# A change to a kernel

A Trainium2 kernel in raw Bass. Each change is traced through the code before it is run; then its result is given, and at the end why.

## The inputs

The reference program's inputs, by name, type and shape:

~~~text
x: float32 [4, 512, 128]
ctx_1024: float32 [4, 77, 128]
L0_ffn_gate_w: float32 [128, 8]
L0_ffn_bias: float32 [8]
L0_ffn_up_w: float32 [8, 128, 512]
L0_ffn_up_b: float32 [8, 512]
L0_ffn_down_w: float32 [8, 512, 128]
L0_ffn_down_b: float32 [8, 128]
L0_ffn_sw_up: float32 [128, 512]
L0_ffn_sb_up: float32 [512]
L0_ffn_sw_down: float32 [512, 128]
L0_ffn_sb_down: float32 [128]
~~~

## The kernel

This version passes the check below. Parts that the changes do not touch are left out, as marked.

~~~python
from contextlib import ExitStack
import concourse.bass as bass
from concourse import mybir
F32 = mybir.dt.float32
F16 = mybir.dt.float16
BF16 = mybir.dt.bfloat16
U32 = mybir.dt.uint32
ALU = mybir.AluOpType
ACT = mybir.ActivationFunctionType
AX_X = mybir.AxisListType.X
P = 128
B, S, H = 4, 512, 128
SMALL = 77
TILES = B * S // P
TPB = S // P
BLOCKS = 16
W = S // BLOCKS
STEPS = SMALL + BLOCKS - 1
LANES = B * BLOCKS
DIST_BOUNDS = 0, 4, 16, 40, STEPS
PAIRS = 2 * (W + 1)
SHIP_BOUNDS = 0, 40, 62, 86, STEPS
PER = 3
QS = -(-(SMALL + 1) // PER)
ABOVE = PER * QS - SMALL
GROUP = 32
READ_BOUNDS = 0, *((s - BLOCKS + ABOVE + 1) // PER for s in SHIP_BOUNDS[2:-1]), QS
LOW = 4 * S
LAG = 14
TERMS = 3
POOL_TILES = 0, 2, 2, 1
PAD = BLOCKS - 1
PITCH = B * S
DRAM_ROWS = SMALL + 2 * PAD + (B - 1) * BLOCKS
CHOICE_PITCH = 2 * PITCH
D_PIECES = 11
BIG = 1e30
EPS = 1e-5
E, TOP = 8, 2
I = 4 * H
NCH = I // P
SLOTS = 2
Y_SLOTS = 4
HALVES = 2
ET = 2 * P
PARTS = ET // P
TILES_EACH = B * S // ET
EXPERT_TILES = (TOP * B * S + E * (ET - 1)) // ET
LOADED_TILES = -(-EXPERT_TILES // SLOTS) * SLOTS
ROUNDS = LOADED_TILES // SLOTS
WSCALE = 256.0
OUT_SCALE = 0.1
def build(nc, x, ctx_in, gate_w, gate_b, up_w, up_b, down_w, down_b, sw_up, sb_up, sw_down, sb_down, out):
    with ExitStack() as stack:
        def sb(name, shape, dt=F32):
            return stack.enter_context(nc.sbuf_tensor(name, shape, dt))
        def sem(name):
            return stack.enter_context(nc.semaphore(name))
        banks = [stack.enter_context(nc.psum_tensor(f"bank{i}", [P, 512], F32)) for i in range(8)]
        arena_a = sb("arena_a", [P, STEPS * (W + 1)])
        arena_b = sb("arena_b", [P, max((STEPS + 1) * (W + 1), (B - 1) * NCH * S // 2)])
        arena_c = sb("arena_c", [P, STEPS * (W + 1)])
        arena_d = sb("arena_d", [P, STEPS * PAIRS])
        dsk = arena_a[0:LANES, :].rearrange("l (s w) -> l s w", w=W + 1)
        cost = arena_b[0:LANES, 0:(STEPS + 1) * (W + 1)].rearrange(
            "l (s w) -> l s w", w=W + 1)
        best = arena_c[0:LANES, :].rearrange("l (s w) -> l s w", w=W + 1)
        arena_f = sb("arena_f", [P, STEPS * PAIRS])
        arena_g = sb("arena_g", [P, (STEPS + 1) * PAIRS])
        choice = arena_f[0:LANES, 0:STEPS * W].bitcast(F16).rearrange("l (s a w) -> l s a w", a=2, w=W)
        goes_left, goes_diag = choice[:, :, 0, :], choice[:, :, 1, :]
        row_plane = arena_f[:, 3 * B * S // 2:3 * B * S // 2 + PER * S].bitcast(F16)
        row_choice = row_plane.rearrange("p (t k a c) -> p t k a c", t=PER, a=2, c=W)
        edge = sb("edge", [LANES, 2])
        ends = sb("ends", [LANES, B])
        end_lane = sb("end_lane", [LANES, 1])
        big = sb("big", [PAD, S])
        x_sb = sb("x_sb", [P, TILES, H])
        ctx_sb = sb("ctx_sb", [SMALL, B, H])
        ident = sb("ident", [P, P])
        ones = sb("ones", [P, SMALL])
        scale_up = sb("scale_up", [P, P])
        minus_one = sb("minus_one", [P, P], F16)
        eps = sb("eps", [P, 1])
        stats = sb("stats", [P, TILES, 6])
        mv = sb("mv", [P, TILES, 2])
        sd = sb("sd", [P, TILES])
        rstd = sb("rstd", [P, TILES])
        shift = sb("shift", [P, TILES])
        row_and_place = sb("row_and_place", [P, TILES, H + 2])
        y = row_and_place[:, :, 0:H]
        yT = arena_f[:, 0:B * S].rearrange("p (b s) -> p b s", s=S)
        ysqT = arena_f[:, B * S:2 * B * S].rearrange("p (b s) -> p b s", s=S)
        ctxm2T = sb("ctxm2T", [P, B, SMALL])
        ctxsq = sb("ctxsq", [SMALL, H])
        aa = sb("aa", [SMALL, B])
        dist = sb("dist", [SMALL, B, S])
        on_path = dist[:, 0:2, :].rearrange("p b s -> p (b s)").bitcast(BF16).rearrange("p (b s) -> p b s", s=S)
        held = dist[:, 2:4, :].rearrange("p b s -> p (b s)").bitcast(F16).rearrange("p (b s) -> p b s", s=S)
        x2 = sb("x2", [P, TILES, H])
        def piece(n):
            return arena_d[:, n * I:(n + 1) * I] if n < D_PIECES else arena_g[:, (n - D_PIECES) * I:(n - D_PIECES + 1) * I]
        exits = arena_b[:, 0:PER * S].bitcast(F16).rearrange("p (k s) -> p k s", k=PER)
        def halves(arena, first, n=1):
            return arena[:, first * S // 2:(first + n) * S // 2].bitcast(F16)
# ... lines 106 to 130 left out
        up_bias = sb("up_bias", [P, E + 1, NCH])
        tile_bias = sb("tile_bias", [P, EXPERT_TILES, NCH])
        down_b_all = sb("down_b_all", [E + 1, H])
        same_token = sb("same_token", [P, TILES, E])
# ... lines 135 to 148 left out
        thresholds = sb("thresholds", [P, TILES_EACH])
        tile_no = sb("tile_no", [P, EXPERT_TILES])
        running = sb("running", [P, E, TILES])
        offset = sb("offset", [P, E, TILES])
# ... lines 153 to 157 left out
        slot = sb("slot", [P, TOP * TILES], U32)
        past = sb("past", [P, EXPERT_TILES, E])
        started = sb("started", [P, EXPERT_TILES, E])
        tile_expert_f = sb("tile_expert_f", [1, EXPERT_TILES])
        tile_expert = sb("tile_expert", [1, EXPERT_TILES], U32)
        yT_hi = arena_a[:, 0:TILES * P // 2].bitcast(F16)
        yT_lo = arena_a[:, TILES * P // 2:TILES * P].bitcast(F16)
        by_token = arena_b[:, 0:TILES * H], arena_c[:, 0:TILES * H]
        accT = arena_d[:, 0:B * S]
        gatesT = ysqT[0:E + 1, :, :].rearrange("e b s -> e (b s)")
        def within(arena, start, shape, dt=F32):
            n = 1
            for m in shape:
                n *= m
            n = n // 2 if dt == F16 else n
            view = arena[:, start:start + n]
            view = view.bitcast(F16) if dt == F16 else view
            names = " ".join("abc"[:len(shape)])
            sizes = dict(zip("abc", shape))
            return view.rearrange(f"p ({names}) -> p {names}", **sizes), start + n
        x_flat = x_sb[:].rearrange("p n d -> p (n d)")
        total, at = within(x_flat, 0, (2, TPB, H))
        result, at = within(x_flat, at, (2, TPB, H))
        hid, at = within(arena_f, 0, (SLOTS, HALVES, I * PARTS // HALVES))
        hid_hi, at = within(arena_d, TILES * H, (SLOTS, HALVES, I * PARTS // HALVES), F16)
        shared_hi = [within(arena_b, b * NCH * S // 2, (NCH, S), F16)[0] for b in range(B - 1)]
        shared_hi.append(within(arena_f, 2 * B * S, (NCH, S), F16)[0])
        y_row, at = within(arena_d, at, (Y_SLOTS, PARTS, H))
        xT_hi, at = within(arena_d, at, (SLOTS, ET), F16)
        S_LAST = at
        xT_lo, at = within(arena_a, TILES * P, (SLOTS, ET), F16)
        hid_lo, at = within(arena_g, 0, (SLOTS, HALVES, I * PARTS // HALVES), F16)
        shared_g, at = within(arena_g, at, (2, S))
        shared_lo = []
        for b in range(B - 1):
            half, at = within(arena_g, at, (NCH, S), F16)
            shared_lo.append(half)
        shared_lo.append(within(arena_d, S_LAST, (NCH, S), F16)[0])
        x_row, at = within(arena_g, at, (SLOTS, PARTS, H + 2))
        row_and_place2, at = within(arena_c, 0, (TILES, H + 2))
        weight = row_and_place[:, :, H + 1], row_and_place2[:, :, H + 1]
        padding = sb("padding", [P, H + 2])
        result_weight = sb("result_weight", [P, EXPERT_TILES * PARTS])
        result_place = sb("result_place", [P, EXPERT_TILES * PARTS], U32)
        peak = sb("peak", [P, B, TPB])
        peak_eps = sb("peak_eps", [P, B, TPB])
        inv_peak = sb("inv_peak", [P, B, TPB])
        dist_dram = nc.dram_tensor("dist_dram", (DRAM_ROWS, PITCH), F32, kind="Internal")
        choice_dram = nc.dram_tensor("choice_dram", (DRAM_ROWS, CHOICE_PITCH), F16, kind="Internal")
        sorted_dram = nc.dram_tensor("sorted_dram", (LOADED_TILES * ET, H + 2), F32, kind="Internal")
        expert_dram = nc.dram_tensor("expert_dram", (TOP * B * S, H), F32, kind="Internal")
        x_in = [sem(f"x_in{b}") for b in range(B)]
        ctx_ld = sem("ctx_ld")
        small_ld = sem("small_ld")
        stage_ld = [sem(f"stage_ld{e}") for e in range(E + 1)]
        const_ready = sem("const_ready")
        pads_ready = sem("pads_ready")
        big_ready = sem("big_ready")
        ffn_const_ready = sem("ffn_const_ready")
        pool_step = sem("pool_step")
        stats_ready = sem("stats_ready")
        var_ready = sem("var_ready")
        sd_ready = sem("sd_ready")
        rstd_ready = sem("rstd_ready")
        y_ready = sem("y_ready")
        yT_in_psum = sem("yT_in_psum")
        yT_ready = sem("yT_ready")
        ctxT_in_psum = sem("ctxT_in_psum")
        ctxT_ready = sem("ctxT_ready")
        aa_ready = sem("aa_ready")
        d2_in_psum = sem("d2_in_psum")
        d2_ready = sem("d2_ready")
        dist_ready = sem("dist_ready")
        pad_out = sem("pad_out")
        dist_out = sem("dist_out")
        dsk_in = [sem(f"dsk_in{k}") for k in range(len(DIST_BOUNDS) - 1)]
        lanes_ready = sem("lanes_ready")
        inputs_ready = sem("inputs_ready")
        cost_ready = sem("cost_ready")
        rows_cleared = sem("rows_cleared")
        above_out = sem("above_out")
        walk_const_ready = sem("walk_const_ready")
        terms_ready = sem("terms_ready")
        term_in_psum = sem("term_in_psum")
        x_in_psum = sem("x_in_psum")
        stays_ready = sem("stays_ready")
        lowered_ready = sem("lowered_ready")
        table_step = sem("table_step")
        whole_exits_ready = sem("whole_exits_ready")
        part_exits_ready = sem("part_exits_ready")
        walked_by_act = sem("walked_by_act")
        walked_by_pool = sem("walked_by_pool")
        walked_by_pe = sem("walked_by_pe")
        met_step = sem("met_step")
        met_ready = sem("met_ready")
        bounds_in_psum = sem("bounds_in_psum")
        bounds_ready = sem("bounds_ready")
        held_ready = sem("held_ready")
# ... lines 256 to 294 left out
        second_rows = sem("second_rows")
        place_kept = sem("place_kept")
        x_row_in = [sem(f"x_row_in{k}") for k in range(SLOTS)]
        xT_in_psum = sem("xT_in_psum")
# ... lines 299 to 302 left out
        hid_hi_ready = sem("hid_hi_ready")
        hid_ready = sem("hid_ready")
        y_done = sem("y_done")
        y_row_ready = sem("y_row_ready")
        y_row_out = [sem(f"y_row_out{k}") for k in range(Y_SLOTS)]
# ... lines 308 to 325 left out
        UP_BANK = 0
        XT_BANKS = 4, 7
        S_DOWN_BANKS = 7, 5
        S_UP_BANKS = 6, 3
        Y_BANKS = 5, 6
        SPLIT_BANKS = 5, 6
        WALK_BANK = 4
        TERM_BANKS = 7, 4
        BOUNDS_BANK = 7
        def batch_tiles(b):
            return slice(b * TPB, (b + 1) * TPB)
        def group_list(g):
            return list(range(g * TPB, (g + 1) * TPB))
        def skewed(dram, s0, s1):
            return bass.AP(tensor=dram, offset=(PAD + s0 - (BLOCKS - 1)) * PITCH + B * S - W,
                           ap=[[PITCH - W, LANES], [PITCH, s1 - s0], [1, W]])
        def matrix_rows(dram, r0, r1, b0=0, b1=B, c0=0, c1=S):
            return bass.AP(tensor=dram, offset=(PAD + r0 + BLOCKS * b0) * PITCH + (B - 1 - b0) * S + c0,
                           ap=[[PITCH, r1 - r0], [BLOCKS * PITCH - S, b1 - b0], [1, c1 - c0]])
        def tiles_of_yT(v, g):
            return v.rearrange("p (t c) -> p t c", c=P)[:, batch_tiles(g), :]
        def skewed_choice(s0, s1):
            return bass.AP(tensor=choice_dram, offset=(PAD + s0 - (BLOCKS - 1)) * CHOICE_PITCH + CHOICE_PITCH - 2 * W,
                           ap=[[CHOICE_PITCH - 2 * W, LANES], [CHOICE_PITCH, s1 - s0], [1, 2 * W]])
        def choice_rows(b, q0, q1):
            return bass.AP(tensor=choice_dram,
                           offset=(PAD + PER * q0 - ABOVE + BLOCKS * b) * CHOICE_PITCH + (B - 1 - b) * 2 * S,
                           ap=[[PER * CHOICE_PITCH, q1 - q0], [CHOICE_PITCH, PER], [1, 2 * S]])
        above_first = bass.AP(tensor=choice_dram, offset=(PAD - ABOVE) * CHOICE_PITCH + (B - 1) * 2 * S,
                              ap=[[BLOCKS * CHOICE_PITCH - 2 * S, B], [CHOICE_PITCH, ABOVE], [1, 2 * S]])
        def read_rows(engine, k, batches):
            q0, q1 = READ_BOUNDS[k - 1], READ_BOUNDS[k]
            for b in batches:
                engine.dma_start(row_plane[b * GROUP + q0:b * GROUP + q1, :].rearrange("q (t c) -> q t c", t=PER),
                                 choice_rows(b, q0, q1)).then_inc(rows_in, 16)
        def summed(n):
            return banks[n // TPB][:, n % TPB * H:(n % TPB + 1) * H]
        def walk(engine, b, meet):
            at, kept, word = [slice(0, 1)], 0, slice(0, 1)
            for n in range(1, QS):
                q = QS - n
                bits = engine.value_load(exits[b * GROUP + q:b * GROUP + q + 1, 0, word].bitcast(mybir.dt.uint16))
                column = bits & (2 * S - 2)
                word = bass.ds(column, 1)
                at.append(bass.ds(column, 1))
                if n >= LAG:
                    if n == LAG:
                        engine.wait_ge(part_exits_ready, PER - 1)
                    last = meet(QS - 1 - kept, at[kept])
                    kept += 1
            while kept < QS:
                last = meet(QS - 1 - kept, at[kept])
                kept += 1
            return last
        block = stack.enter_context(nc.Block())
        @block.sync
        def _(sp):
            for b in range(B):
                sp.dma_start(x_sb[:, batch_tiles(b), :], x_tiles[b]).then_inc(x_in[b], 16)
            sp.wait_ge(big_ready, 1)
            for r0 in (-PAD, SMALL):
                sp.dma_start(matrix_rows(dist_dram, r0, r0 + PAD), big[:].unsqueeze(1).to_broadcast([PAD, B, S])
                             ).then_inc(pad_out, 16)
            for b in range(B):
                sp.wait_ge(dist_ready, b + 1)
                sp.dma_start(matrix_rows(dist_dram, 0, SMALL, b, b + 1), dist[:, b:b + 1, :]).then_inc(dist_out, 16)
            sp.wait_ge(pad_out, 16 * 2)
            sp.wait_ge(dist_out, 16 * B)
            for k, (s0, s1) in enumerate(zip(DIST_BOUNDS, DIST_BOUNDS[1:])):
                sp.dma_start(dsk[:, s0:s1, 1:W + 1], skewed(dist_dram, s0, s1)).then_inc(dsk_in[k], 16)
            sp.dma_start(bias_ld[0:E * NCH, :], up_b.rearrange("e (c p) -> (e c) p", p=P)).then_inc(small_ld, 16)
            sp.dma_start(bias_ld[E * NCH:(E + 1) * NCH, :], sb_up.rearrange("(c p) -> c p", p=P)
                         ).then_inc(small_ld, 16)
            sp.dma_start(gate_ld[:], gate_w).then_inc(small_ld, 16)
            sp.dma_start(gate_b_sb[:], gate_b.partition_broadcast(P)).then_inc(small_ld, 16)
            sp.dma_start(down_b_all[0:E, :], down_b).then_inc(small_ld, 16)
            sp.dma_start(down_b_all[E:E + 1, :], sb_down.rearrange("(a d) -> a d", a=1)).then_inc(small_ld, 16)
            for e in range(E + 1):
                sp.dma_start(piece(2 * e), up_w[e] if e < E else sw_up).then_inc(stage_ld[e], 16)
                sp.dma_start(piece(2 * e + 1).rearrange("p (c d) -> p c d", d=H),
                             (down_w[e] if e < E else sw_down).rearrange("(c p) d -> p c d", p=P)
                             ).then_inc(stage_ld[e], 16)
            sp.wait_ge(ffn_const_ready, 1)
            pads = sorted_dram.ap().rearrange("(j p) d -> p j d", p=P)
            sp.dma_start(pads, padding[:].unsqueeze(1).to_broadcast([P, LOADED_TILES * PARTS, H + 2])
                         ).then_inc(zeroed, 16)
            sp.wait_ge(rows_cleared, 1)
            sp.dma_start(above_first, row_plane[0:B, 0:ABOVE * 2 * S].rearrange("b (t c) -> b t c", t=ABOVE)
                         ).then_inc(above_out, 16)
            sp.wait_ge(above_out, 16)
            def ship(k):
                s0, s1 = SHIP_BOUNDS[k], SHIP_BOUNDS[k + 1]
                sp.wait_ge(compared, s1)
                sp.dma_start(skewed_choice(s0, s1), choice[:, s0:s1].rearrange("l s a w -> l s (a w)")
                             ).then_inc(choice_out[k], 16)
            ship(0)
            ship(1)
            sp.wait_ge(choice_out[0], 16)
            sp.wait_ge(choice_out[1], 16)
            read_rows(sp, 1, range(B))
            ship(2)
            ship(3)
            for k in (2, 3):
                sp.wait_ge(choice_out[k], 16)
                read_rows(sp, k, range(B // 2))
            def load(j, k):
                rows = sorted_dram.ap()[j * ET:(j + 1) * ET, :].rearrange("(p n) d -> p n d", n=PARTS)
                sp.dma_start(x_row[:, k], rows).then_inc(x_row_in[k], 16)
            sp.wait_ge(scattered, 16 * TOP * TILES)
            for k in range(SLOTS):
                load(k, k)
            for j in range(SLOTS, EXPERT_TILES):
                sp.wait_ge(xT_in_psum, j - SLOTS + 1)
                sp.wait_ge(place_kept, j - SLOTS + 1)
                load(j, j % SLOTS)
            for k in range(Y_SLOTS):
                sp.wait_ge(y_row_out[k], 16 * PARTS * len(range(k, EXPERT_TILES, Y_SLOTS)))
            for b in range(B):
                for k in range(TOP):
                    first = k * B * S + b * S
                    sp.dma_start(by_token[k][:, b * S:(b + 1) * S].rearrange("p (n d) -> p n d", d=H),
                                 expert_dram.ap()[first:first + S, :].rearrange("(n p) d -> p n d", p=P)
                                 ).then_inc(by_token_in[b], 16)
            for b in range(B):
                sp.wait_ge(result_ready, b + 1)
                if sum(POOL_TILES[:b + 1]):
                    sp.wait_ge(result_by_pool, sum(POOL_TILES[:b + 1]))
                sp.dma_start(out_tiles[b], result[:, b % 2, :, :]).then_inc(out_done[b % 2], 16)
            for i in range(2):
                sp.wait_ge(out_done[i], 16 * B // 2)
        @block.gpsimd
        def _(pool):
            pool.memset(ident[:], 0.0).then_inc(pool_step, 1)
# ... lines 459 to 492 left out
            pool.memset(gates[:, :, E], WSCALE)
            pool.memset(padding[:], 0.0)
            pool.memset(not_earlier[:], 0.0)
            pool.memset(scale_up[:], 0.0)
            pool.memset(minus_one[:], 0.0)
            pool.memset(ones16[:], 1.0)
            pool.memset(carry_on[:], 1.0)
            pool.iota(thresholds[:], pattern=[[ET, TILES_EACH]], base=0, channel_multiplier=0,
                      allow_small_or_imprecise_dtypes=True)
            pool.iota(row_and_place[:, :, H], pattern=[[P, TILES]], base=0, channel_multiplier=1,
                      allow_small_or_imprecise_dtypes=True)
            pool.iota(tile_no[:], pattern=[[1, EXPERT_TILES]], base=0, channel_multiplier=0,
                      allow_small_or_imprecise_dtypes=True).then_inc(pool_step, 1)
            pool.wait_ge(pool_step, 6)
            pool.memset(carry_on[:, :, 0], 0.0)
            pool.memset(same_token[:, :, 0], 0.0)
            pool.memset(padding[:, H:H + 1], float(TOP * B * S))
            pool.affine_select(out=not_earlier[:], in_=not_earlier[:], compare_op=ALU.is_ge, fill=-1.0, base=-1,
                               pattern=[[1, P]], channel_multiplier=-1).then_inc(ffn_const_ready, 1)
# ... lines 512 to 520 left out
            def meet(q, column):
                group = slice(GROUP, 2 * GROUP)
                return pool.tensor_copy(met_at[group, q, :].unsqueeze(2), exits[group, :, column])
            pool.wait_ge(rows_cleared, 1)
            pool.wait_ge(whole_exits_ready, 1)
# ... lines 526 to 534 left out
            for k, src in enumerate((row_and_place, row_and_place2)):
# ... lines 536 to 538 left out
                for t in range(TILES):
                    pool.indirect_dma_start(
                        out=sorted_dram.ap(), in_=src[:, t, :], in_offset=None,
                        out_offset=bass.IndirectOffsetOnAxis(ap=slot[:, k * TILES + t:k * TILES + t + 1], axis=0)
                    ).then_inc(scattered, 16)
            def keep_place(j):
                pool.wait_ge(x_row_in[j % SLOTS], 16 * (j // SLOTS + 1))
                pool.tensor_copy(result_weight[:, j * PARTS:(j + 1) * PARTS], x_row[:, j % SLOTS, :, H + 1])
                pool.tensor_copy(result_place[:, j * PARTS:(j + 1) * PARTS], x_row[:, j % SLOTS, :, H]
                                 ).then_inc(place_kept, 1)
            ahead = 2 * SLOTS
            for j in range(ahead):
                keep_place(j)
            for j in range(EXPERT_TILES):
                if j + ahead < EXPERT_TILES:
                    keep_place(j + ahead)
                pool.wait_ge(place_kept, j + 1)
                pool.wait_ge(y_row_ready, j + 1)
                for n in range(PARTS):
                    place_of = result_place[:, j * PARTS + n:j * PARTS + n + 1]
                    pool.indirect_dma_start(
                        out=expert_dram.ap(), in_=y_row[:, j % Y_SLOTS, n, :], in_offset=None,
# ... lines 561 to 576 left out
        def _(act):
# ... lines 578 to 624 left out
            def keep(to, row, a, scale, done):
                act.activation(to.rearrange("p (k c) -> p k c", c=W), row_choice[:, row, :, a, :], ACT.Copy, scale=scale
                               ).then_inc(done, 1)
# ... lines 628 to 632 left out
            def meet(q, column):
                group = slice(0, GROUP)
                return act.activation(met_at[group, q, :].unsqueeze(2), exits[group, :, column], ACT.Copy)
            act.wait_ge(whole_exits_ready, 1)
            walk(act, 0, meet).then_inc(walked_by_act, 1)
            def keep_sum(b):
                act.activation(x2[:, batch_tiles(b), :], banks[b][:].rearrange("p (n d) -> p n d", d=H), ACT.Copy
                               ).then_inc(x2_ready, 1)
            for g in range(TPB + 2):
                if g < TPB:
                    t = batch_tiles(g)
                    act.wait_ge(var2_ready, g + 1)
                    act.activation(sd[:, t], mv[:, t, 1], ACT.Sqrt, bias=eps[:]).then_inc(sd2_ready, 1)
                if 0 < g <= TPB:
                    act.wait_ge(shift_ready, g)
                    for t in group_list(g - 1):
                        last = act.activation(y[:, t, :], summed(t), ACT.Identity, bias=shift[:, t:t + 1],
                                              scale=rstd[:, t:t + 1])
                    last.then_inc(y2_ready, 1)
                if g == 1:
                    keep_sum(0)
                if g > 1:
                    act.wait_ge(y2T_in_psum, g - 1)
                    act.activation(tiles_of_yT(yT_hi, g - 2), banks[4 + g - 2][:].rearrange("p (b t) -> p b t", t=P),
                                   ACT.Copy).then_inc(y2T_hi_ready, 1)
            act.wait_ge(logits_ready, 1)
            act.activation(score[:], logits[:], ACT.Sigmoid).then_inc(score_ready, 1)
            for b in range(1, B):
                keep_sum(b)
            act.wait_ge(gatesT_in_psum, 1)
            for b in range(B):
                act.activation(gatesT[:, b * S:(b + 1) * S], banks[b][0:E + 1, :], ACT.Copy).then_inc(gatesT_ready, 1)
            def shared():
                def keep_down(b):
                    act.wait_ge(s_down_done, b + 1)
                    act.activation(accT[:, b * S:(b + 1) * S], banks[S_DOWN_BANKS[b % 2]][:], ACT.Copy
                                   ).then_inc(accT_ready, 1)
                for n in range(B * NCH):
                    act.wait_ge(s_up_done, n + 1)
                    if n >= 2:
                        act.wait_ge(s_hid_ready, n - 1)
                    act.activation(shared_g[:, n % 2, :], banks[S_UP_BANKS[n % 2]][:], ACT.Gelu,
                                   bias=up_bias[:, E, n % NCH:n % NCH + 1], scale=1.0 / WSCALE).then_inc(s_gelu_done, 1)
                    if n % NCH == NCH - 1 and n >= 3 * NCH - 1:
                        keep_down(n // NCH - 2)
                for b in range(B - 2, B):
                    keep_down(b)
            def x_high(j, k):
                act.wait_ge(xT_in_psum, j + 1)
                act.activation(xT_hi[:, k, :], banks[XT_BANKS[k]][:, 0:ET], ACT.Copy).then_inc(xT_hi_ready, 1)
            def gelu(j, k):
                for m in range(HALVES):
                    act.wait_ge(up_done, j * HALVES + (m + 1))
                    if j >= SLOTS:
                        act.wait_ge(hid_ready, (j - SLOTS) * HALVES + (m + 1))
                    for q in range(NCH // HALVES):
                        cols = slice(q * ET, (q + 1) * ET)
                        bias = tile_bias[:, j:j + 1, m * (NCH // HALVES) + q]
                        last = act.activation(hid[:, k, m, cols], banks[UP_BANK + HALVES * k + m][:, cols], ACT.Gelu,
                                              bias=bias, scale=1.0 / WSCALE)
                    last.then_inc(gelu_done, 1)
            def y_copy(j):
                act.wait_ge(y_done, j + 1)
                if j >= Y_SLOTS:
                    act.wait_ge(y_row_out[j % Y_SLOTS], j // Y_SLOTS * (16 * PARTS))
                for n in range(PARTS):
                    last = act.activation(y_row[:, j % Y_SLOTS, n], banks[Y_BANKS[j % SLOTS]][:, n * H:(n + 1) * H],
                                          ACT.Copy, scale=result_weight[:, j * PARTS + n:j * PARTS + n + 1])
                last.then_inc(y_row_ready, 1)
            shared()
            for j in range(SLOTS):
                x_high(j, j)
            act.wait_ge(tile_bias_ready, NCH)
            for j in range(EXPERT_TILES + SLOTS):
                if j >= SLOTS:
                    act.wait_ge(place_kept, j - SLOTS + 1)
                    y_copy(j - SLOTS)
                if j < EXPERT_TILES:
                    gelu(j, j % SLOTS)
                if j + SLOTS < EXPERT_TILES:
                    x_high(j + SLOTS, j % SLOTS)
            for b in range(B):
                if POOL_TILES[b]:
                    act.wait_ge(tail, 2 * b + 2)
                    if b >= 2:
                        act.wait_ge(out_done[b % 2], 16 * (b // 2))
                for n in range(TPB - POOL_TILES[b], TPB):
                    act.activation(result[:, b % 2, n, :], total[:, b % 2, n, :], ACT.Copy,
                                   scale=inv_peak[:, b, n:n + 1]).then_inc(scaled_by_act, 1)
        @block.tensor
        def _(pe):
            pe.wait_ge(const_ready, 1)
            pe.wait_ge(ctx_ld, 16)
            for b in range(B):
                mm = pe.transpose(banks[7][:, b * SMALL:(b + 1) * SMALL], ctx_sb[:, b, :], ident[0:SMALL, 0:SMALL])
            mm.then_inc(ctxT_in_psum, 1)
            for b in range(B + 1):
                if b < B:
                    for n in range(TPB):
                        pe.wait_ge(y_ready, b * TPB + n + 1)
                        mm = pe.transpose(banks[b][:, n * P:(n + 1) * P], y[:, b * TPB + n, :], ident[:])
                    mm.then_inc(yT_in_psum, 1)
                if b:
                    if b == 1:
                        pe.wait_ge(ctxT_ready, 1)
                    pe.wait_ge(yT_ready, 2 * b - 1)
                    pe.matmul(banks[3 + b][0:SMALL, :], ctxm2T[:, b - 1, :], yT[:, b - 1, :], start=True, stop=False)
                    pe.wait_ge(yT_ready, 2 * b)
                    pe.matmul(banks[3 + b][0:SMALL, :], ones[:], ysqT[:, b - 1, :], start=False, stop=True
                              ).then_inc(d2_in_psum, 1)
            pe.wait_ge(small_ld, 16 * 6)
            pe.transpose(banks[0][:, 0:(E + 1) * NCH], bias_ld[:], ident[0:(E + 1) * NCH, 0:(E + 1) * NCH]
                         ).then_inc(biasT_in_psum, 1)
            pe.wait_ge(split_const_ready, 1)
            pe.wait_ge(d2_ready, B)
            for n in range(2 * (E + 1)):
                hi = up_hi if n % 2 == 0 else down_hi
                o = banks[SPLIT_BANKS[n % 2]][:]
                pe.wait_ge(stage_ld[n // 2], 32)
                if n >= 2:
                    pe.wait_ge(halves_lo, n - 1)
                pe.matmul(o, scale_up[:], piece(n), start=True, stop=False)
                pe.wait_ge(halves_hi, n + 1)
                pe.matmul(o, minus_one[:], hi[:, n // 2 * I:(n // 2 + 1) * I], start=False, stop=True
# ... lines 757 to 769 left out
            def meet(q, column):
                return pe.matmul(banks[WALK_BANK][:, q * PER:(q + 1) * PER], minus_one[:], exits[:, :, column],
                                 start=True, stop=True)
# ... lines 773 to 784 left out
            for g in range(B):
                pe.wait_ge(on_path_ready, g + 1)
                for n in range(TPB):
                    for k in reversed(range(TERMS)):
                        mm = pe.matmul(summed(g * TPB + n), on_path[:, g, n * P:(n + 1) * P], ctx_terms[:, k, g, :],
                                       start=False, stop=n == TPB - 1 and k == 0)
                mm.then_inc(added_in_psum, 1)
            for g in range(TPB):
# ... lines 793 to 818 left out
            def three_passes(o, a_hi, a_lo, b_hi, b_lo, start, stop):
                pe.matmul(o, a_hi, b_hi, start=start, stop=False)
                pe.matmul(o, a_hi, b_lo, start=False, stop=False)
                return pe.matmul(o, a_lo, b_hi, start=False, stop=stop)
            def shared_up(b, c):
                n = b * NCH + c
                if n == 1:
                    pe.wait_ge(gatesT_ready, B)
                if n >= 2:
                    pe.wait_ge(s_gelu_done, n - 1)
                w = slice(E * I + c * P, E * I + (c + 1) * P)
                t = slice(b * S, (b + 1) * S)
                three_passes(banks[S_UP_BANKS[n % 2]][:], up_hi[:, w], up_lo[:, w], yT_hi[:, t], yT_lo[:, t],
                             True, True).then_inc(s_up_done, 1)
            def shared_down(b):
                pe.wait_ge(s_hid_ready, (b + 1) * NCH)
                if b >= 2:
                    pe.wait_ge(accT_ready, b - 1)
                o = banks[S_DOWN_BANKS[b % 2]][:]
                pe.matmul(o, down_b_all[:], gatesT[:, b * S:(b + 1) * S], start=True, stop=False)
                for c in range(NCH):
                    w = slice(E * I + c * P, E * I + (c + 1) * P)
                    mm = three_passes(o, down_hi[:, w], down_lo[:, w], shared_hi[b][:, c, :], shared_lo[b][:, c, :],
                                      False, c == NCH - 1)
                mm.then_inc(s_down_done, 1)
            def shared():
                for b in range(B + 2):
                    if b < B:
                        for c in range(NCH):
                            shared_up(b, c)
                    if b >= 2:
                        shared_down(b - 2)
            expert_reg = [pe.alloc_register(f"expert{k}") for k in range(SLOTS)]
            def turn(j, k):
                pe.wait_ge(x_row_in[k], (j // SLOTS + 1) * 16)
                for n in range(PARTS):
                    mm = pe.transpose(banks[XT_BANKS[k]][:, n * P:(n + 1) * P], x_row[:, k, n, 0:H], ident[:])
                mm.then_inc(xT_in_psum, 1)
            def up(j, k):
                pe.reg_load(expert_reg[k], tile_expert[0:1, j:j + 1])
                e = pe.snap(expert_reg[k], min_val=0, max_val=E - 1)
                pe.wait_ge(xT_ready, j + 1)
                for m in range(HALVES):
                    for q in range(NCH // HALVES):
                        c = m * (NCH // HALVES) + q
                        o = banks[UP_BANK + HALVES * k + m][:, q * ET:(q + 1) * ET]
                        w = bass.ds(e * I + c * P, P)
                        mm = three_passes(o, up_hi[:, w], up_lo[:, w], xT_hi[:, k, :], xT_lo[:, k, :], True, True)
                    mm.then_inc(up_done, 1)
            def down(j, k):
                e = pe.snap(expert_reg[k], min_val=0, max_val=E - 1)
                pe.wait_ge(hid_ready, j * HALVES + HALVES)
                for n in range(PARTS):
                    for c in range(NCH):
                        w = bass.ds(e * I + c * P, P)
                        m, q = c // (NCH // HALVES), c % (NCH // HALVES)
                        h = slice(q * ET + n * P, q * ET + (n + 1) * P)
                        mm = three_passes(banks[Y_BANKS[k]][:, n * H:(n + 1) * H], hid_hi[:, k, m, h], hid_lo[:, k, m, h],
                                          down_hi[:, w], down_lo[:, w], c == 0, c == NCH - 1)
                mm.then_inc(y_done, 1)
            shared()
            pe.wait_ge(table_ready, 1)
            pe.wait_ge(accT_ready, B)
            for j in range(SLOTS):
                turn(j, j)
            for j in range(EXPERT_TILES + SLOTS):
                if j >= SLOTS:
                    down(j - SLOTS, j % SLOTS)
                if j < EXPERT_TILES:
                    up(j, j % SLOTS)
                if j + SLOTS < EXPERT_TILES:
                    turn(j + SLOTS, j % SLOTS)
            pe.wait_ge(gelu_done, EXPERT_TILES * HALVES)
            for t in range(TILES):
                mm = pe.transpose(banks[t // TPB][:, t % TPB * P:(t % TPB + 1) * P], accT[:, t * P:(t + 1) * P], ident[:])
# ... lines 894 to 896 left out
        def _(dve):
            def norm_stats(src, tiles, done, stats_sem, var_sem):
                for n in tiles:
                    ins = dve.bn_stats(stats[:, n, :], src(n))
                ins.then_inc(stats_sem, 1)
                dve.wait_ge(stats_sem, done + 1)
                for n in tiles:
                    ins = dve.bn_aggr(mv[:, n, :], stats[:, n, :])
                ins.then_inc(var_sem, 1)
            def norm_apply(src, b, sd_sem, rstd_sem, y_sem):
                t = batch_tiles(b)
                dve.wait_ge(sd_sem, b + 1)
                dve.reciprocal(rstd[:, t], sd[:, t]).then_inc(rstd_sem, 1)
                dve.wait_ge(rstd_sem, b + 1)
                for n in range(b * TPB, (b + 1) * TPB):
                    ins = dve.tensor_scalar(y[:, n, :], src[:, n, :], mv[:, n, 0:1], rstd[:, n:n + 1],
                                            ALU.subtract, ALU.mult)
                    if y_sem is y_ready:
                        ins.then_inc(y_sem, 1)
                if y_sem is not y_ready:
                    ins.then_inc(y_sem, 1)
# ... lines 918 to 954 left out
            def lift(row, src, to, done):
                dve.wait_ge(lowered_ready, row)
                dve.tensor_tensor(below, src, lowered[row], ALU.add).then_inc(table_step, 1)
                dve.wait_ge(table_step, done + 1)
                dve.tensor_tensor(below[:, 1:S], below[:, 1:S], src[:, 0:S - 1], ALU.max).then_inc(table_step, 1)
                dve.wait_ge(table_step, done + 2)
                dve.wait_ge(stays_ready, row + 1)
                return dve.tensor_tensor_scan(to, stays[row], below, 0.0, ALU.mult, ALU.min)
            def aim(row):
                return dve.tensor_tensor(targets[row].rearrange("p (k c) -> p k c", c=W),
                                         columns[:].rearrange("p (k c) -> p k c", c=W), row_choice[:, row, :, 1, :],
                                         ALU.subtract)
            def leave(row, to):
                return dve.tensor_tensor_scan(to, stays[row], targets[row], 0.0, ALU.mult, ALU.min)
# ... lines 969 to 1006 left out
            for q in reversed(range(QS)):
                last = dve.tensor_copy(met_at[group, q, :].unsqueeze(2), exits[group, :, at[QS - 1 - q]])
            last.then_inc(met_step, 1)
            dve.wait_ge(met_step, 1)
            def own(group):
                return own_q[group, 0, :].unsqueeze(1).to_broadcast([group.stop - group.start, PER, QS])
            dve.wait_ge(walked_by_act, 1)
            dve.wait_ge(walked_by_pool, 1)
# ... lines 1015 to 1021 left out
            dve.wait_ge(met_step, 3)
            dve.tensor_tensor(met_batch[:], met_sum[:].unsqueeze(2).to_broadcast([P, PER, B]),
                              of_batch[:].unsqueeze(1).to_broadcast([P, PER, B]), ALU.mult).then_inc(met_ready, 1)
            dve.wait_ge(bounds_in_psum, 1)
            dve.tensor_copy(bounds[:].rearrange("p k b -> p (k b)"), banks[BOUNDS_BANK][0:SMALL, 0:2 * B]
                            ).then_inc(bounds_ready, 1)
            dve.wait_ge(bounds_ready, 1)
            def trace_path(b):
                dve.tensor_scalar(held[:, b], columns[0:SMALL], bounds[:, 0, b:b + 1], bounds[:, 1, b:b + 1],
                                  ALU.max, ALU.min).then_inc(held_ready, 1)
                dve.wait_ge(held_ready, b + 1)
                dve.tensor_tensor(on_path[:, b], held[:, b], columns[0:SMALL], ALU.is_equal).then_inc(on_path_ready, 1)
# ... lines 1034 to 1052 left out
            def per_tile(v):
                return v.unsqueeze(2).to_broadcast([P, TILES, E])
            def per_expert(v):
                return v.unsqueeze(1).to_broadcast([P, TILES, E])
            def each_tile(v, n=TILES):
                return v.unsqueeze(2).to_broadcast([P, E, n])
            steps = [0]
            def routed(ins, meanwhile=None):
                steps[0] += 1
                ins.then_inc(route, 1)
                if meanwhile:
                    meanwhile()
                dve.wait_ge(route, steps[0])
# ... lines 1066 to 1085 left out
            routed(dve.tensor_tensor(exceeds[:], each_tile(running[:, :, TILES - 1], TILES_EACH),
                                     thresholds[:].unsqueeze(1).to_broadcast([P, E, TILES_EACH]), ALU.is_gt),
                   lambda: dve.tensor_tensor(weight[1], top[:, 1, :], denom[:], ALU.mult))
            routed(dve.tensor_reduce(tiles_of[:], exceeds[:], AX_X, ALU.add),
                   lambda: dve.tensor_tensor(offset[:], banks[4][:, 0:P].rearrange("p (e n) -> p e n", e=E), running[:],
                                             ALU.add).then_inc(aside_ready, 1))
            routed(dve.tensor_tensor_scan(tiles_upto[:], ones[:, 0:E], tiles_of[:], 0.0, ALU.mult, ALU.add))
            routed(dve.tensor_tensor(tiles_before[:], tiles_upto[:], tiles_of[:], ALU.subtract))
            dve.wait_ge(aside_ready, 1)
            routed(dve.scalar_tensor_tensor(place[:].rearrange("p n e -> p e n"), each_tile(tiles_before[:]), float(ET),
                                            offset[:], ALU.mult, ALU.add))
            routed(dve.tensor_tensor(part[:, 0], pick[:, 0], place[:], ALU.mult),
                   lambda: dve.tensor_tensor(part[:, 1], pick[:, 1], place[:], ALU.mult).then_inc(aside_ready, 1))
            with nc.allow_low_precision(reason="one whole number and zeros"):
                for k in range(TOP):
                    if k:
                        dve.wait_ge(aside_ready, 2)
                    dve.tensor_reduce(slot[:, k * TILES:(k + 1) * TILES], part[:, k], AX_X, ALU.add
                                      ).then_inc(slots_ready, 1)
            dve.wait_ge(slots_ready, 2)
            for k in range(TOP):
                routed(dve.scalar_tensor_tensor(part[:, k], pick[:, k], WSCALE, per_tile(weight[k]),
                                                ALU.mult, ALU.mult))
            dve.tensor_tensor(gates[:, :, 0:E], part[:, 0], part[:, 1], ALU.add).then_inc(gates_ready, 1)
            def every_tile(v):
                return v.unsqueeze(1).to_broadcast([P, EXPERT_TILES, E])
            tile_nos = tile_no[:].unsqueeze(2).to_broadcast([P, EXPERT_TILES, E])
            routed(dve.tensor_tensor(past[:], every_tile(tiles_upto[:]), tile_nos, ALU.is_le))
            routed(dve.tensor_reduce(tile_expert_f[:], past[0:1], AX_X, ALU.add))
            dve.tensor_scalar(tile_expert[:], tile_expert_f[:], float(E - 1), None, ALU.min).then_inc(table_ready, 1)
            def shared():
                for n in range(B * NCH):
                    b, c = n // NCH, n % NCH
                    dve.wait_ge(s_gelu_done, n + 1)
                    dve.tensor_copy(shared_hi[b][:, c, :], shared_g[:, n % 2, :]).then_inc(s_hi_ready, 1)
                    dve.wait_ge(s_hi_ready, n + 1)
                    dve.tensor_tensor(shared_lo[b][:, c, :], shared_g[:, n % 2, :], shared_hi[b][:, c, :], ALU.subtract
                                      ).then_inc(s_hid_ready, 1)
                routed(dve.tensor_tensor(started[:], every_tile(tiles_before[:]), tile_nos, ALU.is_le))
                routed(dve.tensor_tensor(started[:], started[:], past[:], ALU.subtract))
                dve.wait_ge(up_bias_ready, 1)
                for c in range(NCH):
                    routed(dve.tensor_tensor(past[:], started[:], every_tile(up_bias[:, 0:E, c]), ALU.mult))
                    ins = dve.tensor_reduce(tile_bias[:, :, c], past[:], AX_X, ALU.add)
                    ins.then_inc(tile_bias_ready, 1)
                    dve.wait_ge(tile_bias_ready, c + 1)
            def x_low(j, k):
                dve.wait_ge(xT_hi_ready, j + 1)
                dve.tensor_tensor(xT_lo[:, k, :], banks[XT_BANKS[k]][:, 0:ET], xT_hi[:, k, :], ALU.subtract
                                  ).then_inc(xT_ready, 1)
            def hid_halves(j, k):
                for m in range(HALVES):
                    dve.wait_ge(gelu_done, j * HALVES + (m + 1))
                    if m == 0 and j >= SLOTS:
                        dve.wait_ge(y_done, j - SLOTS + 1)
                    dve.tensor_copy(hid_hi[:, k, m, :], hid[:, k, m, :]).then_inc(hid_hi_ready, 1)
                    dve.wait_ge(hid_hi_ready, j * HALVES + (m + 1))
                    dve.tensor_tensor(hid_lo[:, k, m, :], hid[:, k, m, :], hid_hi[:, k, m, :], ALU.subtract
                                      ).then_inc(hid_ready, 1)
            shared()
            for j in range(SLOTS):
                x_low(j, j)
            for j in range(EXPERT_TILES):
                hid_halves(j, j % SLOTS)
                if j + SLOTS < EXPERT_TILES:
                    x_low(j + SLOTS, j % SLOTS)
            def add_shared(b):
                dve.wait_ge(pair_ready, b + 1)
                if b >= 2:
                    dve.wait_ge(result_ready, b - 1)
                    if sum(POOL_TILES[:b - 1]):
                        dve.wait_ge(result_by_pool, sum(POOL_TILES[:b - 1]))
                dve.wait_ge(acc_in_psum, b + 1)
                dve.tensor_tensor(total[:, b % 2].rearrange("p n d -> p (n d)"), by_token[0][:, b * S:(b + 1) * S],
                                  banks[b][:], ALU.add).then_inc(total_ready, 1)
            def find_peak(b):
                dve.wait_ge(total_ready, b + 1)
                dve.tensor_reduce(peak[:, b, :], total[:, b % 2], AX_X, ALU.max, apply_absolute_value=True
                                  ).then_inc(peak_ready, 1)
            add_shared(0)
            find_peak(0)
            for b in range(B):
                dve.wait_ge(peak_ready, b + 1)
                dve.tensor_scalar(peak_eps[:, b, :], peak[:, b, :], 1e-6 * WSCALE / OUT_SCALE, None, ALU.add
                                  ).then_inc(tail, 1)
                if b + 1 < B:
                    add_shared(b + 1)
                dve.wait_ge(tail, 2 * b + 1)
                dve.reciprocal(inv_peak[:, b, :], peak_eps[:, b, :]).then_inc(tail, 1)
                if b + 1 < B:
                    find_peak(b + 1)
                dve.wait_ge(tail, 2 * b + 2)
                if b >= 2:
                    dve.wait_ge(out_done[b % 2], 16 * (b // 2))
                for n in range(TPB - POOL_TILES[b]):
                    ins = dve.scalar_tensor_tensor(result[:, b % 2, n, :], total[:, b % 2, n, :],
                                                   inv_peak[:, b, n:n + 1], x2[:, b * TPB + n, :], ALU.mult, ALU.add)
                ins.then_inc(result_ready, 1)
_INS = ["x", "ctx_1024"] + ["L0_ffn_" + n for n in ("gate_w", "bias", "up_w", "up_b", "down_w", "down_b",
                                                   "sw_up", "sb_up", "sw_down", "sb_down")]
def kernel(**inputs):
    import numpy as np
    import concourse.bacc as bacc
# ... lines 1189 to 1191 left out
    for name in _INS:
        a = np.ascontiguousarray(inputs[name])
        arrays[f"in_{name}"] = a
        args.append(nc.dram_tensor(f"in_{name}", a.shape, mybir.dt.from_np(a.dtype), kind="ExternalInput").ap())
    args.append(nc.dram_tensor("out_0", (B, S, H), F32, kind="ExternalOutput").ap())
# ... lines 1197 to 1200 left out
~~~

## The check

Each version is built for the chip and then run in the instruction-level simulator with its race detector on. The run must end, and the outputs must be finite and agree with the reference within bounds. A version can fail by a data race, a semaphore race, a deadlock, NaN or inf, wrong values, a read of memory that it has not written, or a refusal by the build. The simulator fills memory that was never written with NaN and refuses most reads of bytes that still belong to an earlier tile.

## Change 1, to the kernel above

~~~diff
--- before.py
+++ after.py
@@ -46,8 +46,6 @@
 PARTS = ET // P
 TILES_EACH = B * S // ET
 EXPERT_TILES = (TOP * B * S + E * (ET - 1)) // ET
-LOADED_TILES = -(-EXPERT_TILES // SLOTS) * SLOTS
-ROUNDS = LOADED_TILES // SLOTS
 WSCALE = 256.0
 OUT_SCALE = 0.1
 def build(nc, x, ctx_in, gate_w, gate_b, up_w, up_b, down_w, down_b, sw_up, sb_up, sw_down, sb_down, out):
@@ -204,7 +202,7 @@
         inv_peak = sb("inv_peak", [P, B, TPB])
         dist_dram = nc.dram_tensor("dist_dram", (DRAM_ROWS, PITCH), F32, kind="Internal")
         choice_dram = nc.dram_tensor("choice_dram", (DRAM_ROWS, CHOICE_PITCH), F16, kind="Internal")
-        sorted_dram = nc.dram_tensor("sorted_dram", (LOADED_TILES * ET, H + 2), F32, kind="Internal")
+        sorted_dram = nc.dram_tensor("sorted_dram", (EXPERT_TILES * ET, H + 2), F32, kind="Internal")
         expert_dram = nc.dram_tensor("expert_dram", (TOP * B * S, H), F32, kind="Internal")
         x_in = [sem(f"x_in{b}") for b in range(B)]
         ctx_ld = sem("ctx_ld")
@@ -407,7 +405,7 @@
                              ).then_inc(stage_ld[e], 16)
             sp.wait_ge(ffn_const_ready, 1)
             pads = sorted_dram.ap().rearrange("(j p) d -> p j d", p=P)
-            sp.dma_start(pads, padding[:].unsqueeze(1).to_broadcast([P, LOADED_TILES * PARTS, H + 2])
+            sp.dma_start(pads, padding[:].unsqueeze(1).to_broadcast([P, EXPERT_TILES * PARTS, H + 2])
                          ).then_inc(zeroed, 16)
             sp.wait_ge(rows_cleared, 1)
             sp.dma_start(above_first, row_plane[0:B, 0:ABOVE * 2 * S].rearrange("b (t c) -> b t c", t=ABOVE)
@@ -683,8 +681,6 @@
             def gelu(j, k):
                 for m in range(HALVES):
                     act.wait_ge(up_done, j * HALVES + (m + 1))
-                    if j >= SLOTS:
-                        act.wait_ge(hid_ready, (j - SLOTS) * HALVES + (m + 1))
                     for q in range(NCH // HALVES):
                         cols = slice(q * ET, (q + 1) * ET)
                         bias = tile_bias[:, j:j + 1, m * (NCH // HALVES) + q]
@@ -705,7 +701,6 @@
             act.wait_ge(tile_bias_ready, NCH)
             for j in range(EXPERT_TILES + SLOTS):
                 if j >= SLOTS:
-                    act.wait_ge(place_kept, j - SLOTS + 1)
                     y_copy(j - SLOTS)
                 if j < EXPERT_TILES:
                     gelu(j, j % SLOTS)
@@ -1136,8 +1131,6 @@
             def hid_halves(j, k):
                 for m in range(HALVES):
                     dve.wait_ge(gelu_done, j * HALVES + (m + 1))
-                    if m == 0 and j >= SLOTS:
-                        dve.wait_ge(y_done, j - SLOTS + 1)
                     dve.tensor_copy(hid_hi[:, k, m, :], hid[:, k, m, :]).then_inc(hid_hi_ready, 1)
                     dve.wait_ge(hid_hi_ready, j * HALVES + (m + 1))
                     dve.tensor_tensor(hid_lo[:, k, m, :], hid[:, k, m, :], hid_hi[:, k, m, :], ALU.subtract
~~~

### Trace

1. The hunks in order.
   - `LOADED_TILES` and `ROUNDS` are deleted.
   - `sorted_dram` and its padding DMA are sized by `EXPERT_TILES` (semaphore `zeroed`).
   - `gelu` loses its `hid_ready` wait, which guards `hid`.
   - The ACT loop loses its `place_kept` wait, which guards `result_weight`.
   - `hid_halves` loses its `y_done` wait, which guards `hid_hi` and `hid_lo`.

2. Sizes. `EXPERT_TILES` = (4096 + 8·255)//256 = 6136//256 = 23, and the old `LOADED_TILES` was 24. `sorted_dram` becomes 5888 rows. The pad view has 5888/128 = 46 blocks, and `EXPERT_TILES * PARTS` = 46, so the shapes match. `load` runs over j = 0..22 and its last row is 5887. Can a scatter land beyond that? The sum of ceil(n_e/256) is at most 23, so every slot is below 5888. No printed line still names the deleted constants; the left-out lines cannot be checked.

3. `hid` without `hid_ready`. `gelu(j)` overwrites `hid[:, k, m]`, which DVE read for tile j-2. ACT still waits `up_done` ≥ 2j+m+1. PE runs `down(j-2)` and then `up(j)`, and `down(j-2)` begins with `pe.wait_ge(hid_ready, j * HALVES + HALVES)` for its own j. For j = 2 this means `hid_ready` ≥ 2 before `up(2)` issues; for j = 22 it means ≥ 42. Both halves of the old tile have then been read. That PE wait closes the question.

4. `hid_hi`/`hid_lo` without `y_done`. DVE overwrites slot k for tile j, which `down(j-2)` reads. DVE waits `gelu_done` ≥ 2j+m+1. On ACT, `y_copy(j-2)` comes before `gelu(j)` and starts with `act.wait_ge(y_done, j + 1)` for its own index, so `y_done` ≥ j-1. At j = 2 that is 1, and at j = 22 it is 21, exactly the removed values. The increment is on the last matmul of `down`, and the Trainium skill's TensorE page says matmuls complete in program order. The removed wait was implied.

5. `result_weight` without `place_kept`. Pool's `keep_place(j)` writes columns 2j and 2j+1, and ACT's `y_copy(j)` reads them as `scale=`. The old wait was `place_kept` ≥ j+1. Does another chain give that value? SP waits `place_kept` ≥ j-1 before `load(j)`, whose `x_row_in` releases `turn(j)` on PE. In PE iteration i the order is `down(i-2)`, `up(i)`, `turn(i+2)`, so before `down(j)` the turn of tile j+3 has been issued, if that tile exists.
   - j = 0: `turn(3)` precedes `down(0)`, and `load(3)` needed `place_kept` ≥ 2. One was needed; covered.
   - j = 10: `load(13)` needed 12, against 11. Covered.
   - j = 19: `load(22)` needed 21, against 20. Covered.
   - j = 20: the last turn is 22, giving 21, against 21. Covered with nothing to spare.
   - j = 21: still only 21, against 22. Not covered.
   - j = 22: only 21, against 23. Not covered.

6. A second chain for tiles 21 and 22. `y_copy(21)` waits `y_row_out[1]` ≥ 21//4·32 = 160, which counts tiles 1, 5, 9, 13 and 17. Pool issues tile 17's DMAs after issuing `keep_place(21)`, since `ahead` is 4. But between them stand only `pool.wait_ge(place_kept, j + 1)`, here ≥ 18, and a `y_row_ready` wait ≥ 18. Neither waits for the increment to 22. For tile 22, `y_row_out[2]` ≥ 160 ends with tile 18, whose DMA follows `keep_place(22)` with a wait of only 19.

7. Does Pool issue order suffice there? The Trainium skill's GPSIMD page warns that completion gates only what waits on the instruction's semaphore, and that one Q7 core may begin the next instruction while others still write. DMA completion does not carry `place_kept` ≥ 22 or 23, since Pool had waited only for 18 or 19. The chain stops at issue order, so the reads of columns 42–45 have no stated ordering against their writes.

8. Other paths to ACT for those two tiles: `y_done` comes through PE and `hid_ready`, neither of which depends on Pool beyond `load(22)`. `tile_bias_ready` is from DVE and earlier. No printed line adds an edge. In time, the copies for 21 and 22 run about four tiles ahead, so values would probably still be right.

9. Weighing. The sizes and two of the three removed waits are covered. The fault that remains is `result_weight` for the last two tiles, ordered only by Pool's issue of a copy before a DMA. A race report is the forecast; the doubt is whether the detector counts Pool program order through a software-generated DMA as ordering, in which case the version passes.

Verdict before the run: it fails with a data race (chance of passing: 45 in 100).

### Result

The version failed with a data race.

~~~text
RaceCondition: Single-core race (core 0)
READ(result_weight) without proper synchronization with prior op WRITE(result_weight) which is Pool instruction #186, but this READ is only synchronized with Pool instructions through #183.
Prior Instruction I-1012 :  PL TensorCopy wait:S[x_row_in1]>=176 out=[dt.float32@result_weight_set+42:[[46, 128], [1, 2]]] in=[dt.float32@arena_g_set+5509:[[6138, 128], [130, 2]]] 
Current Instruction I-1962 : ACT Activation wait:S[y_row_out1]>=160 out=[dt.float32@arena_d_set+3328:[[6072, 128], [1, 128]]] in=[dt.float32@bank6_set:[[512, 128], [1, 128]], 0, dt.float32@result_weight_set+42:[[46, 128], [1, 1]], 0] func=ActivationFunctionType.Copy 
~~~

## Trying a fix

Steps 5 to 7 found this. Pool #186, waiting `x_row_in1` ≥ 176, is `keep_place(21)` writing from column 42; ACT's `y_copy(21)`, waiting `y_row_out1` ≥ 160, is synchronized with Pool only through #183. The deleted ACT wait on `place_kept` must return.

~~~diff
--- before.py
+++ after.py
@@ -702,4 +702,5 @@
             for j in range(EXPERT_TILES + SLOTS):
                 if j >= SLOTS:
+                    act.wait_ge(place_kept, j - SLOTS + 1)
                     y_copy(j - SLOTS)
                 if j < EXPERT_TILES:
~~~

Before `y_copy(21)` ACT waits for `place_kept` ≥ 22, and before `y_copy(22)` for 23; Pool increments it 23 times, early enough to leave no new cycle. The sizes and the two other removed waits stay as changed, covered by `hid_ready` through PE and `y_done` through ACT. The remaining risk is a second report that the first one hid, or a left-out line that used a deleted constant, which the completed build makes unlikely. Chance of passing: 95 in 100.

The patched version passed the check.

The passing run confirms that this one line closes the reported race with the size changes and the two other removals kept; it was not run on a chip. The patch cures the fault and gives back one removed line. "must return" is too strong: one wait for `place_kept` ≥ 23 before `y_copy(21)` would cover both uncovered tiles. Up to tile 20 the restored wait adds no order, since `load` already implies its counts.

## Why change 1 failed

A semaphore orders a read after a write only through an increment that follows the write. The completion of a later Pool DMA is not such an increment for an earlier Pool copy that Pool had neither waited for nor drained before issuing the DMA, as the GPSIMD page's rule on completion also has it. Before the change, ACT's own wait on `place_kept` protected these reads. On a chip (not run) the copy is issued about four tiles ahead.

The trace in hindsight. Steps 5 to 7 decided it, and their counts hold, as do the size sums in step 2 and the removed-wait values in steps 3 and 4.

Step 9's doubt is settled: the detector does not take Pool program order through the DMA as ordering. The failing run names tile 21 only; the gap of tile 22 is the same fault by the count, was not run on its own, and is closed in the patched version. That version leaves the waits of steps 3 and 4 removed, so the simulator accepts those chains. Step 2 left open whether unprinted lines use the deleted names; both versions built, which answers it as far as the build reaches those lines.

To carry over. When a per-tile wait is dropped because later loads imply it, recount the implied value for the last tiles, where no further load exists; a DMA issued later on Pool does not vouch for an earlier Pool copy unless Pool, before issuing the DMA, waited on an increment that follows the copy or executed an explicit drain after the copy.
